# Pacing of the sync engine's tile loads in the second mixture-of-experts layer

A Trainium2 kernel in raw Bass, reviewed for correctness before it was run.

## The reference

~~~python
import numpy as np
import jax
import jax.numpy as jnp
def _softmax(x, axis=-1):
    return jax.nn.softmax(x, axis=axis)
def _gelu(x):
    return jax.nn.gelu(x, approximate=True)
def _silu(x):
    return jax.nn.silu(x)
def _sigmoid(x):
    return jax.nn.sigmoid(x)
def _layernorm(x, axis=-1, eps=1e-05):
    m = jnp.mean(x, axis=axis, keepdims=True)
    v = jnp.var(x, axis=axis, keepdims=True)
    return (x - m) / jnp.sqrt(v + eps)
def _scatter_add(tgt, idx, src, axis=0):
    return tgt.at[idx].add(src)
def _segment_sum(src, seg, n):
    return jax.ops.segment_sum(src, seg, n)
kernel_name = 'mk_adj_ffn_d2_adj_r2_13e86f'
def setup_inputs(seed: int=0):
    np.random.seed(seed)
    _w = jnp.asarray
    def _rec_inputs():
        import jax
        import jax.numpy as jnp
        _gk = jax.random.key(seed)
        x = -0.0002928 + 1 * jax.random.normal(jax.random.fold_in(_gk, 1), (128, 128, 128), jnp.float32)
        _w = (1.0 + jnp.arange(128, dtype=jnp.float32)) ** (-0.5)
        _w = _w / _w.mean()
        _pij = jnp.clip(0.03125 * _w[:, None] * _w[None, :], 0.0, 1.0)
        _a = jax.random.uniform(jax.random.fold_in(_gk, 2), (128, 128)) < _pij
        adj = _a.astype(jnp.int32)
        return (x, adj)
    x, adj = _rec_inputs()
    def _L0_gnn_setup():
        import jax, jax.numpy as jnp
        import numpy as np
        NEG_BIG = -9000000000000000.0
        key = jax.random.key(seed)
        k1, k2, k3, k4 = jax.random.split(key, 4)
        bs, N, Fin, Fout = (8, 1024, 128, 128)
        x = jax.random.normal(k1, (bs, N, Fin), dtype=jnp.float32)
        adj = jax.random.randint(k2, (N, N), 0, 2, dtype=jnp.int32)
        W = jax.random.normal(k3, (Fin, Fout), dtype=jnp.float32) * (1.414 / np.sqrt(Fin))
        a = jax.random.normal(k4, (2 * Fout, 1), dtype=jnp.float32) * 0.1
        return {'x': x, 'adj': adj, 'W': W, 'a': a}
    _L0_gnn_all = _L0_gnn_setup()
    _L0_gnn_in = {k: v for k, v in _L0_gnn_all.items() if k in ('W', 'a')}
    del _L0_gnn_all
    def _L0_ffn_setup():
        import jax, jax.numpy as jnp
        import numpy as np
        E = 8
        K = 2
        D = 128
        H = 256
        DOUT = 128
        EPS = 1e-05
        key = jax.random.key(seed)
        ks = jax.random.split(key, 9)
        s = 0.02
        return {'x': jax.random.normal(ks[0], (4, 4096, D), jnp.float32), 'gamma': 1.0 + 0.05 * jax.random.normal(ks[1], (D,), jnp.float32), 'beta': 0.05 * jax.random.normal(ks[2], (D,), jnp.float32), 'Wr': 0.01 * jax.random.normal(ks[3], (D, E), jnp.float32), 'br': jnp.zeros((E,), jnp.float32), 'W1': s * jax.random.normal(ks[4], (E, D, H), jnp.float32), 'b1': s * jax.random.normal(ks[5], (E, H), jnp.float32), 'W2': s * jax.random.normal(ks[6], (E, H, DOUT), jnp.float32), 'b2': s * jax.random.normal(ks[7], (E, DOUT), jnp.float32)}
    _L0_ffn_all = _L0_ffn_setup()
    _L0_ffn_in = {k: v for k, v in _L0_ffn_all.items() if k in ('gamma', 'beta', 'Wr', 'br', 'W1', 'b1', 'W2', 'b2')}
    del _L0_ffn_all
    def _L1_gnn_setup():
        import jax, jax.numpy as jnp
        import numpy as np
        IN_F = 128
        OUT_F = 128
        ALPHA = 0.01
        NEG_INF = -1000000000.0
        key = jax.random.key(seed)
        k_inp, k_adj, k_W, k_a = jax.random.split(key, 4)
        inp = jax.random.normal(k_inp, (8, 1024, IN_F), dtype=jnp.float32)
        adj = jax.random.randint(k_adj, (1024, 1024), 0, 2, dtype=jnp.int32)
        gain = 1.414
        lim_W = gain * np.sqrt(6.0 / (IN_F + OUT_F))
        W = jax.random.uniform(k_W, (IN_F, OUT_F), minval=-lim_W, maxval=lim_W, dtype=jnp.float32)
        lim_a = gain * np.sqrt(6.0 / (2 * OUT_F + 1))
        a = jax.random.uniform(k_a, (2 * OUT_F, 1), minval=-lim_a, maxval=lim_a, dtype=jnp.float32)
        return {'inp': inp, 'adj': adj, 'W': W, 'a': a}
    _L1_gnn_all = _L1_gnn_setup()
    _L1_gnn_in = {k: v for k, v in _L1_gnn_all.items() if k in ('W', 'a')}
    del _L1_gnn_all
    def _L1_ffn_setup():
        import jax, jax.numpy as jnp
        import numpy as np
        B, K, D = (256, 16, 128)
        E = 32
        H = int(D * 0.25)
        key = jax.random.key(seed)
        ks = jax.random.split(key, 7)
        d_rs = D ** (-0.5)
        h_rs = H ** (-0.5)
        x = jax.random.normal(ks[0], (B, K, D), dtype=jnp.float32)
        router_w = jax.random.uniform(ks[1], (E, D), jnp.float32, -d_rs, d_rs)
        router_b = jax.random.uniform(ks[2], (E,), jnp.float32, -d_rs, d_rs)
        W1 = jax.random.uniform(ks[3], (E, D, H), jnp.float32, -h_rs, h_rs)
        b1 = jax.random.uniform(ks[4], (E, H), jnp.float32, -h_rs, h_rs)
        W2 = jax.random.uniform(ks[5], (E, H, D), jnp.float32, -d_rs, d_rs)
        b2 = jax.random.uniform(ks[6], (E, D), jnp.float32, -d_rs, d_rs)
        return {'x': x, 'router_w': router_w, 'router_b': router_b, 'W1': W1, 'b1': b1, 'W2': W2, 'b2': b2}
    _L1_ffn_all = _L1_ffn_setup()
    _L1_ffn_in = {k: v for k, v in _L1_ffn_all.items() if k in ('router_w', 'router_b', 'W1', 'b1', 'W2', 'b2')}
    del _L1_ffn_all
    return {'x': x, 'adj': adj, 'L0_gnn_W': _L0_gnn_in['W'], 'L0_gnn_a': _L0_gnn_in['a'], 'L0_ffn_gamma': _L0_ffn_in['gamma'], 'L0_ffn_beta': _L0_ffn_in['beta'], 'L0_ffn_Wr': _L0_ffn_in['Wr'], 'L0_ffn_br': _L0_ffn_in['br'], 'L0_ffn_W1': _L0_ffn_in['W1'], 'L0_ffn_b1': _L0_ffn_in['b1'], 'L0_ffn_W2': _L0_ffn_in['W2'], 'L0_ffn_b2': _L0_ffn_in['b2'], 'L1_gnn_W': _L1_gnn_in['W'], 'L1_gnn_a': _L1_gnn_in['a'], 'L1_ffn_router_w': _L1_ffn_in['router_w'], 'L1_ffn_router_b': _L1_ffn_in['router_b'], 'L1_ffn_W1': _L1_ffn_in['W1'], 'L1_ffn_b1': _L1_ffn_in['b1'], 'L1_ffn_W2': _L1_ffn_in['W2'], 'L1_ffn_b2': _L1_ffn_in['b2']}
def reference(x, adj, L0_gnn_W, L0_gnn_a, L0_ffn_gamma, L0_ffn_beta, L0_ffn_Wr, L0_ffn_br, L0_ffn_W1, L0_ffn_b1, L0_ffn_W2, L0_ffn_b2, L1_gnn_W, L1_gnn_a, L1_ffn_router_w, L1_ffn_router_b, L1_ffn_W1, L1_ffn_b1, L1_ffn_W2, L1_ffn_b2):
    import jax
    import jax.numpy as jnp
    def _L0_gnn_ref(x, adj, W, a):
        import jax, jax.numpy as jnp
        import numpy as np
        NEG_BIG = -9000000000000000.0
        alpha = 0.2
        h = jnp.matmul(x, W)
        Fout = h.shape[-1]
        a1, a2 = (a[:Fout, 0], a[Fout:, 0])
        s1 = jnp.einsum('bnf,f->bn', h, a1)
        s2 = jnp.einsum('bnf,f->bn', h, a2)
        e = jax.nn.leaky_relu(s1[:, :, None] + s2[:, None, :], negative_slope=alpha)
        attention = jnp.where(adj[None, :, :] > 0, e, NEG_BIG)
        attention = jax.nn.softmax(attention, axis=-1)
        h_prime = jnp.matmul(attention, h)
        return jax.nn.elu(h_prime)
    def _L0_ffn_ref(x, gamma, beta, Wr, br, W1, b1, W2, b2):
        import jax, jax.numpy as jnp
        import numpy as np
        E = 8
        K = 2
        D = 128
        H = 256
        DOUT = 128
        EPS = 1e-05
        mu = jnp.mean(x, axis=-1, keepdims=True)
        var = jnp.mean(jnp.square(x - mu), axis=-1, keepdims=True)
        xn = (x - mu) * jax.lax.rsqrt(var + EPS) * gamma + beta
        logits = jnp.einsum('bsd,de->bse', xn, Wr) + br
        top_vals, top_idx = jax.lax.top_k(logits, K)
        w = jax.nn.softmax(top_vals, axis=-1)
        w_full = jnp.einsum('bsk,bske->bse', w, jax.nn.one_hot(top_idx, E, dtype=w.dtype))
        y = jnp.zeros(x.shape[:-1] + (DOUT,), x.dtype)
        for e in range(E):
            h = jax.nn.gelu(jnp.einsum('bsd,dh->bsh', xn, W1[e]) + b1[e], approximate=False)
            y_e = jnp.einsum('bsh,hd->bsd', h, W2[e]) + b2[e]
            y = y + y_e * w_full[..., e, None]
        return y
    def _L1_gnn_ref(inp, adj, W, a):
        import jax, jax.numpy as jnp
        import numpy as np
        IN_F = 128
        OUT_F = 128
        ALPHA = 0.01
        NEG_INF = -1000000000.0
        h = jnp.matmul(inp, W)
        a1 = a[:OUT_F, 0]
        a2 = a[OUT_F:, 0]
        e_src = jnp.einsum('bnf,f->bn', h, a1)
        e_dst = jnp.einsum('bnf,f->bn', h, a2)
        e = jax.nn.leaky_relu(e_src[:, :, None] + e_dst[:, None, :], negative_slope=ALPHA)
        e = jnp.where(adj[None, :, :] == 0, NEG_INF, e)
        attention = jax.nn.softmax(e, axis=-1)
        h_prime = jnp.matmul(attention, h)
        return jax.nn.relu(h_prime)
    def _L1_ffn_ref(x, router_w, router_b, W1, b1, W2, b2):
        import jax, jax.numpy as jnp
        import numpy as np
        B, K, D = (256, 16, 128)
        E = 32
        H = int(D * 0.25)
        xf = x.reshape(-1, D)
        logits = xf @ router_w.T + router_b
        idx = jnp.argmax(logits, axis=-1)
        w1t = jnp.take(W1, idx, axis=0)
        h = jnp.einsum('nd,ndh->nh', xf, w1t) + jnp.take(b1, idx, axis=0)
        h = jax.nn.relu(h)
        w2t = jnp.take(W2, idx, axis=0)
        out = jnp.einsum('nh,nhd->nd', h, w2t) + jnp.take(b2, idx, axis=0)
        out = jax.nn.relu(out)
        return out.reshape(x.shape)
    x = x + _L0_gnn_ref(_layernorm(x, axis=-1), adj, L0_gnn_W, L0_gnn_a)
    x = x + _L0_ffn_ref(_layernorm(x, axis=-1), L0_ffn_gamma, L0_ffn_beta, L0_ffn_Wr, L0_ffn_br, L0_ffn_W1, L0_ffn_b1, L0_ffn_W2, L0_ffn_b2)
    x = x + _L1_gnn_ref(_layernorm(x, axis=-1), adj, L1_gnn_W, L1_gnn_a)
    x = x + _L1_ffn_ref(_layernorm(x, axis=-1), L1_ffn_router_w, L1_ffn_router_b, L1_ffn_W1, L1_ffn_b1, L1_ffn_W2, L1_ffn_b2)
    return x
_drawn_inputs = setup_inputs
def setup_inputs(seed=0):
    import zlib
    import numpy as np
    out = dict(_drawn_inputs(seed))
    spreads = {'L0_ffn_br': (0.0, 0.268)}
    factors = {'L0_ffn_gamma': 8.0,
     'L0_ffn_beta': 8.0,
     'L0_ffn_Wr': 3.211,
     'L0_ffn_b1': 8.0,
     'L0_ffn_b2': 3.821,
     'L1_ffn_b1': 7.033,
     'L1_ffn_b2': 2.816}
    for name, (base, spread) in spreads.items():
        noise = np.random.default_rng([zlib.crc32(name.encode()), seed]).standard_normal(out[name].shape)
        drawn = base * np.exp(spread * noise) if base else spread * noise
        out[name] = jnp.asarray(drawn.astype(out[name].dtype))
    for name, factor in factors.items():
        out[name] = (out[name] * factor).astype(out[name].dtype)
    return out
~~~

## The kernel before

This version passed the check below.

Parts that the change does not touch are left out, as marked.

~~~python
from contextlib import ExitStack
import concourse.bass as bass
from concourse import mybir
F32 = mybir.dt.float32
BF16 = mybir.dt.bfloat16
I32 = mybir.dt.int32
U32 = mybir.dt.uint32
ALU = mybir.AluOpType
ACT = mybir.ActivationFunctionType
AX = mybir.AxisListType
P = 128
NGRAPH = 128
G = 4
T = G * P
NG = NGRAPH // G
NTOK = NGRAPH * P
E0, H0 = 8, 256
E1, H1 = 32, 32
EPS = 1e-5
SLOPE = (0.2, 0.01)
MASKED = -(2.0 ** 100)
REGION = NTOK + 2 * P
NB = (E0 * (E0 - 1) // 2, E1)
NTILE = (NTOK // P + NB[0] - 1, NTOK // P + NB[1])
QUADS = NTILE[1] // 4
SECOND = {i: i - 2 for i in range(3, QUADS + 2)}
SECOND[1] = 0
DUMMY = (NB[0] // 2 * REGION, NB[1] // 2 * REGION)
ROW = 132
WLO, WHI, RS, ID = 128, 129, 130, 131
RA = ROW
NOWHERE = 1 << 20
EW = H0 + 2
PW = 2 * EW
VW = H1 + 1 + P
XW = P + 1
TWOS = [(t, 2) for t in range(0, NTILE[0] - 1, 2)] + [(t, 1) for t in range(NTILE[0] // 2 * 2, NTILE[0])]
OF_TILE = [(j, t - a) for j, (a, k) in enumerate(TWOS) for t in range(a, a + k)]
NX, NS, ND = 7, 10, 4
APART = 6
def first_of_two(n):
    return 0 if n % NS < (n - APART) % NS else 1
BATCH = [[(2 * b, 2) for b in range(NG // 2)] for l in range(2)]
ORDER = [(l * NG + g, k) for l in range(2) for g, k in BATCH[l]]
OF_GROUP = {g + d: b for b, (g, k) in enumerate(ORDER) for d in range(k)}
LAST = {g + k - 1: b for b, (g, k) in enumerate(ORDER)}
# ... lines 47 to 52 left out
PART = [[{parts(b)[p]: b for b in range(len(ORDER)) if ORDER[b][0] // NG == l} for p in range(4)] for l in range(2)]
RB = 4 * G
LOGITS = (T - G * E0, T - G * E1)
def program(nc, x, adj, W_0, a_0, gamma, beta, Wr, br, W1_0, b1_0, W2_0, b2_0,
            W_1, a_1, rw, rb, W1_1, b1_1, W2_1, b2_1, out):
    with ExitStack() as ctx:
        def sb(name, shape, dt=F32):
            return ctx.enter_context(nc.sbuf_tensor(name, shape, dt))
        sems = {}
        def sem(name):
            if name not in sems:
                sems[name] = ctx.enter_context(nc.semaphore(name))
# ... lines 65 to 68 left out
        bank = [ctx.enter_context(nc.psum_tensor(f"bank{i}", [P, T], F32)) for i in range(8)]
        TP, XP, HB, SM = bank[0], bank[1], bank[4], bank[7]
        SB, AB = bank[2:4], bank[5:7]
        xs0 = nc.dram_tensor("xs0", [DUMMY[0] + P, ROW], F32, kind="Internal").ap()
        xs1 = nc.dram_tensor("xs1", [DUMMY[1] + P, ROW], F32, kind="Internal").ap()
        xs = (xs0, xs1)
        x2d = nc.dram_tensor("x2d", [NTOK, XW], F32, kind="Internal").ap()
        wpd = nc.dram_tensor("wpd", [NB[0] * P, PW], F32, kind="Internal").ap()
        orow = out.rearrange("g t f -> (g t) f")
        xg = (x.rearrange("(n g) t f -> n t g f", g=G), x2d.rearrange("(n g t) f -> n t g f", g=G, t=P))
        ident = sb("ident", [P, P])
        identb = sb("identb", [P, P], BF16)
        onesb = sb("onesb", [P, P], BF16)
        below = sb("below", [P, P], BF16)
        cmat = sb("cmat", [P, P])
        eps = sb("eps", [P, 2, 2 * G])
        eps1 = sb("eps1", [P, G])
        powers = sb("powers", [P, E0])
        codes = sb("codes", [P, NB[0]])
        neghalf = sb("neghalf", [P, 2 * G])
        mask = [sb(f"mask{l}", [P, P], BF16) for l in range(2)]
        wraw = [sb(f"wraw{l}", [P, P + 2]) for l in range(2)]
        wcat = [sb(f"wcat{l}", [P, P]) for l in range(2)]
        wa1 = [sb(f"wa1_{l}", [P, P]) for l in range(2)]
        wa2 = [sb(f"wa2_{l}", [P, P]) for l in range(2)]
        gcol = sb("gcol", [P, 1])
        gk = sb("gk", [P, 1])
        bcol = sb("bcol", [P, 1])
        b1row = sb("b1row", [E0 * 2, P])
        b1t = sb("b1t", [E0 * 2, P])
        bdiag = sb("bdiag", [P, E0 * 2, E0 * 2])
        wr_sb = sb("wr_sb", [P, E0])
        wrg = sb("wrg", [P, E0])
        wrc = [sb("wrc0", [P, E0]), sb("wrc1", [P, E1])]
        cl = [sb("cl0", [P, E0]), sb("cl1", [P, E1])]
        brrow = sb("brrow", [P, E0])
        rw_row = sb("rw_row", [E1, P])
        rwT = sb("rwT", [P, E1])
        w1c = sb("w1c", [P, E0, EW])
        w2s = sb("w2s", [P, E0 * H0])
        b2s = sb("b2s", [P, E0 * P])
        vt = sb("vt", [P, E1, VW])
        revi = sb("revi", [P, E1], I32)
        rev = sb("rev", [P, E1])
        iotai = sb("iotai", [P, E1 + 1], I32)
        iota = sb("iota", [P, E1 + 1])
        tcoli = sb("tcoli", [P, 2], I32)
        tcol = sb("tcol", [P, 2])
        regi = sb("regi", [P, E1 // 2], I32)
        regf = sb("regf", [P, E1 // 2])
        first = [sb(f"first{l}", [P, NB[l] // 2, 2]) for l in range(2)]
        sgn = sb("sgn", [P, E1 // 2, 2])
        shift = sb("shift", [P, E1 // 2, 2])
        pad = sb("pad", [P, ROW])
        xb = [sb(f"xb{s}", [P, G, XW]) for s in range(NX)]
        xs_ = sb("xs_", [P, G, P])
        xT = sb("xT", [P, T])
        x1T = sb("x1T", [P, T])
        st = sb("st", [P, 2 * G, 6])
        dm = sb("dm", [P, 2 * G])
        sm = sb("sm", [P, 2 * G])
        qm = sb("qm", [P, 2 * G])
        var = sb("var", [P, 2 * G])
        mv = sb("mv", [P, G, 2])
        ve = sb("ve", [P, 2 * G])
        hg = [sb(f"hg{s}", [P, T]) for s in range(3)]
        nmax = sb("nmax", [P, G])
        nm = sb("nm", [P, G])
        p1 = sb("p1", [P, G, P])
        p2 = sb("p2", [P, G, P])
        pm = sb("pm", [P, G, P])
        pt = sb("pt", [P, T])
        rsum = sb("rsum", [P, G])
        rinv = [sb(f"rinv{s}", [P, G]) for s in range(3)]
        ee = sb("ee", [P, G, P])
        rl = sb("rl", [P, G, P])
        qq = sb("qq", [P, G, P])
        staged = sb("staged", [P, NS, G, ROW + 1])
        stag = [staged[:, s, :, :] for s in range(NS)]
        lgb = sb("lgb", [P, 2 * G * E1])
        lg = sb("lg", [P, 2 * G * E1])
        la = sb("la", [P, 2 * G * E1])
        lk = sb("lk", [P, 2 * G * E1])
        ma = sb("ma", [P, RB])
        mb = sb("mb", [P, RB])
        k1 = sb("k1", [P, RB])
        k2 = sb("k2", [P, RB])
        sd = sb("sd", [P, RB])
        hd = sb("hd", [P, RB])
        th = sb("th", [P, RB])
        ka = sb("ka", [P, RB])
        oh = sb("oh", [P, RB * NB[0]], BF16)
        base = [sb(f"base{s}", [P, E1]) for s in range(2)]
        pos = sb("pos", [P, RB * NB[0]])
        posoh = sb("posoh", [P, RB * NB[0]])
        dst = [sb(f"dst{s}", [P, RB], U32) for s in range(ND)]
        cnt = sb("cnt", [P, E1])
        cnti = sb("cnti", [P, E1], I32)
        ntsh = sb("ntsh", [P, E1], I32)
        cum = [sb(f"cum{s}", [P, 2 * E1]) for s in range(2)]
        ge = sb("ge", [P, 2, E1])
        gc = sb("gc", [P, 2, E1])
        bk = sb("bk", [P, 2])
        start = sb("start", [P, 2])
        off = sb("off", [P, 2])
        ohb = sb("ohb", [P, 2, E1])
        rb_ = sb("rb_", [P, E1])
        rbs = sb("rbs", [P, 2])
        sgs = sb("sgs", [P, 2])
        ta = sb("ta", [P, 2])
        tb = sb("tb", [P, 2])
        tc = sb("tc", [P, 2])
        td = sb("td", [P, 2])
        fillf = sb("fillf", [P, E1])
        filli = [sb(f"filli{l}", [P, E1], I32) for l in range(2)]
        tabf = [sb(f"tabf{l}", [P, 4, 2]) for l in range(2)]
        tab = [sb(f"tab{l}", [8, P], I32) for l in range(2)]
        hqT = [sb(f"hqT{s}", [H1 + 1, T]) for s in range(2)]
        with ExitStack() as early:
            def raw(name, shape, dt=F32):
                return early.enter_context(nc.sbuf_tensor(name, shape, dt))
            adj_i = raw("adj_i", [P, P], I32)
            adj_f = raw("adj_f", [P, P])
            arow = raw("arow", [P, 2, 2, P])
            wprod = raw("wprod", [P, 2, 2, P])
            w1raw = raw("w1raw", [P, E0 * H0])
            w1g = raw("w1g", [P, E0 * H0])
            b2raw = raw("b2raw", [P, E0 * P])
            v1raw = raw("v1raw", [P, E1 * H1])
        NXI, NW, NO = 20, 6, 14
        with ExitStack() as first_mixture:
            def fm(name, shape):
                return first_mixture.enter_context(nc.sbuf_tensor(name, shape, F32))
            xi = [fm(f"xi{s}", [P, ROW]) for s in range(NXI)]
            wt = [fm(f"wt{s}", [P, PW]) for s in range(NW)]
            xn = [fm(f"xn{s}", [P, P]) for s in range(2)]
            xnT = [fm(f"xnT{s}", [P, P]) for s in range(2)]
            hT = [fm(f"hT{s}", [P, 4, P]) for s in range(2)]
            xr = [fm(f"xr{s}", [P, P]) for s in range(3)]
            ya = [fm(f"ya{s}", [P, P]) for s in range(2)]
            ob = fm("ob", [P, NO, XW])
            st2 = [fm(f"st2_{s}", [P, 6]) for s in range(2)]
            mv2 = [fm(f"mv2_{s}", [P, 2, 2]) for s in range(2)]
            ve2 = fm("ve2", [P, 2])
        TX = [bank[0][:, 0:P], bank[1][:, 0:P]]
        HID = [bank[2][:, :].rearrange("p (j s) -> p j s", j=4), bank[3][:, :].rearrange("p (j s) -> p j s", j=4)]
        YB = [bank[4][:, 0:2 * P], bank[5][:, 0:2 * P]]
        NXQ, NOQ, NVQ = 12, 8, 5
        xq = [sb(f"xq{s}", [P, G, ROW]) for s in range(NXQ)]
        xnq = sb("xnq", [P, G, P])
        xnqT = sb("xnqT", [P, T])
        vq = [sb(f"vq{s}", [P, G, H1 + 1]) for s in range(NVQ)]
        oq = [sb(f"oq{s}", [P, G, P]) for s in range(NOQ)]
        TQ, HQ, YQ = bank[0], bank[1:3], bank[3:5]
        def numbers(engine, ap, top):
            return nc.values_load_multi_w_load_instructions(
                ap, engines=[engine], min_val=0, max_val=top,
                skip_runtime_bounds_check_because="the table is made from counts of rows")[1]
        def column(engine, l, k, t, top):
            n = min(8, NTILE[l] - t)
            return numbers(engine, tab[l][2 * k + t // P:2 * k + t // P + 1, t % P:t % P + n], top)
        def rows_out(t):
            j = OF_TILE[t][0]
            return sem(f"x2_out{j % 8}"), 16 * sum(TWOS[a][1] for a in range(j % 8, j + 1, 8))
        vflat = vt[:, :, :].rearrange("p e c -> p (e c)")
        def g4(t):
            return t[:, :].rearrange("p (g f) -> p g f", g=G)
        block = ctx.enter_context(nc.Block())
        @block.sync
        def _(sp):
            def const(name, dst_, src):
                sp.dma_start(dst_, src).then_inc(sem(name), 16)
            def load(n):
                l, g = divmod(n, NG)
                after(sp, "x1", n - NX)
                sp.dma_start(xb[n % NX][:, :, 0:(P, XW)[l]], xg[l][g]).then_inc(sem(f"x_in{n % NX}"), 16)
            def fills(l, half):
                sp.wait_ge(sem("fill_row"), l + 1)
                for r in numbers(mybir.EngineType.SP, filli[l][0:1, 16 * half:min(16 * half + 16, NB[l])], DUMMY[l] - P):
                    sp.dma_start(xs[l][bass.ds(r, P), :], pad[:, :]).then_inc(sem(f"filled{l}"), 16)
            def scattered(l):
                for s in range(NS):
                    uses = sum(1 for n in range((l + 1) * NG) if n % NS == s)
                    sp.wait_ge(sem(f"scattered{s}"), 16 * G * uses)
                sp.wait_ge(sem(f"filled{l}"), 16 * (NB[l] + 1))
            load(0)
            const("graph_in", wraw[0][:, 0:P], W_0)
            const("graph_in", wraw[1][:, 0:P], W_1)
            for l, a in enumerate((a_0, a_1)):
                const("graph_in", arow[:, l, :, :], a.rearrange("(o k f) u -> o k (f u)", o=1, k=2).broadcast_to([P, 2, P]))
            const("adj_in", adj_i[:, :], adj)
            load(1)
            const("route_in", gcol[:, :], gamma.rearrange("(p u) -> p u", u=1))
            const("route_in", bcol[:, :], beta.rearrange("(p u) -> p u", u=1))
            const("route_in", wr_sb[:, :], Wr)
            const("route_in", brrow[:, :], br.rearrange("(u e) -> u e", u=1).broadcast_to([P, E0]))
            const("route_in", rw_row[:, :], rw)
            const("route_in", cl[1][:, :], rb.rearrange("(u e) -> u e", u=1).broadcast_to([P, E1]))
            const("w1_in", w1raw[:, :].rearrange("p (e h) -> p e h", e=E0), W1_0.rearrange("e d h -> d e h"))
            const("w1_in", b1row[:, :], b1_0.rearrange("e (c p) -> (e c) p", c=2))
            for n in range(2, NX):
                load(n)
            for c in range(2):
                const("w2_in", w2s[:, c * E0 * P:(c + 1) * E0 * P].rearrange("p (e d) -> p e d", e=E0),
                      W2_0[:, c * P:(c + 1) * P, :].rearrange("e p d -> p e d"))
            const("b2_in", b2raw[:, :], b2_0.rearrange("(u e) d -> u (e d)", u=1).broadcast_to([P, E0 * P]))
            const("v_in", v1raw[:, :].rearrange("p (e h) -> p e h", e=E1), W1_1.rearrange("e d h -> d e h"))
            sp.wait_ge(sem("vt_zero"), 1)
            const("v2_in", vt[0:H1, :, H1 + 1:VW], W2_1.rearrange("e h d -> h e d"))
            const("v2_in", vt[H1:H1 + 1, :, H1 + 1:VW], b2_1.rearrange("(u e) d -> u e d", u=1))
            sp.dma_start(vt[0:H1, :, H1], b1_1.rearrange("e h -> h e"), allow_slow_non_contiguous=True).then_inc(sem("v2_in"), 16)
            sp.wait_ge(sem("pad"), 2)
            for l in range(2):
                sp.dma_start(xs[l][DUMMY[l]:DUMMY[l] + P, :], pad[:, :]).then_inc(sem(f"filled{l}"), 16)
            pairs = [(a, b) for a in range(E0) for b in range(a + 1, E0)]
            for n in range(NX, NG):
                load(n)
                if n == NX + 1:
                    sp.wait_ge(sem("w1c"), 1)
                    sp.wait_ge(sem("spare"), 4)
                for k in range(max(2 * (n - NX - 1), 0), min(2 * (n - NX - 1) + 2, len(pairs))):
                    for h in range(2):
                        sp.dma_start(wpd[k * P:(k + 1) * P, h * EW:(h + 1) * EW],
                                     w1c[:, pairs[k][h], :]).then_inc(sem("wpd"), 16)
            fills(0, 0)
            scattered(0)
            sp.wait_ge(sem("wpd"), 16 * 2 * len(pairs))
            sp.wait_ge(sem("table"), 1)
            for t in range(NTILE[0]):
                if t >= NXI:
                    sp.wait_ge(*rows_out(t - NXI))
                if t % 8 == 0:
                    row = column(mybir.EngineType.SP, 0, 0, t, DUMMY[0])
                    wrow = column(mybir.EngineType.SP, 0, 1, t, (NB[0] - 1) * P)
                sp.dma_start(xi[t % NXI][:, :], xs0[bass.ds(row[t % 8], P), :]).then_inc(sem(f"tile_in{t % NXI}"), 16)
                after(sp, "gelu", t - NW)
                sp.dma_start(wt[t % NW][:, :], wpd[bass.ds(wrow[t % 8], P), :]).then_inc(sem(f"wt_in{t % NW}"), 16)
            for t in range(NTILE[0] - 15, NTILE[0], 2):
                sp.wait_ge(*rows_out(t))
            for n in range(NG, 2 * NG):
                load(n)
            fills(1, 0)
            scattered(1)
            sp.wait_ge(sem("table"), 2)
            for t in range(NTILE[1]):
                j, q = divmod(t, 4)
                if q == 0 and j >= NXQ:
                    sp.wait_ge(sem(f"stored{(j - NXQ) % NOQ}"), 16 * G * ((j - NXQ) // NOQ + 1))
                if t % 8 == 0:
                    row = column(mybir.EngineType.SP, 1, 0, t, DUMMY[1])
                sp.dma_start(xq[j % NXQ][:, q, :], xs1[bass.ds(row[t % 8], P), :]).then_inc(sem(f"tile_in{j % NXQ}"), 16)
            for s in range(NOQ):
                uses = sum(1 for j in range(QUADS) if j % NOQ == s)
                sp.wait_ge(sem(f"stored{s}"), 16 * G * uses)
        @block.gpsimd
        def _(pool):
            pool.memset(ident[:, :], 0.0).then_inc(sem("zeroed"), 1)
            pool.wait_ge(sem("zeroed"), 1)
            pool.affine_select(out=ident[:, :], in_=ident[:, :], compare_op=ALU.not_equal, fill=1.0, base=0,
                               pattern=[[-1, P]], channel_multiplier=1).then_inc(sem("ident"), 1)
            pool.memset(neghalf[:, :], -0.5)
            for h in range(2):
                pool.memset(eps[:, h, h * G:(h + 1) * G], EPS)
                pool.memset(eps[:, h, (1 - h) * G:(2 - h) * G], EPS * EPS / (1.0 + EPS))
            pool.memset(eps1[:, :], EPS).then_inc(sem("eps"), 1)
            def spreads(l, i):
                n = l * NG + i
                enters, leaves = l == 0 and i + 1 < NG, i >= 5
                h = first_of_two(n + 1)
                after(pool, "moments", n + 1)
                if enters:
                    after(pool, "xn_g", n + 1 - NS)
                if leaves:
                    m = n - 5
                    s = m % NS
                    if m >= NS:
                        pool.wait_ge(sem(f"scattered{s}"), 16 * G * (m // NS))
                after(pool, "rstd", n)
                own = slice(0, 2 * G) if enters and leaves else slice(h * G, (h + 1) * G) if enters else slice((1 - h) * G, (2 - h) * G)
                e = eps[:, h, own] if l == 0 else eps1[:, :]
                v = var[:, own] if l == 0 else mv[:, :, 1]
                pool.tensor_tensor(ve[:, own], v, e, ALU.add).then_inc(sem("var_eps"), 1)
                after(pool, "var_eps", n + 1)
                if enters and leaves:
                    low, high = sorted([(n + 1) % NS, s])
                    column_ = [RA, RS] if low != s else [RS, RA]
                    (whole, half, row) = staged[:, low:high + 1:high - low, :, RS].ap
                    lower = staged[:, low, :, column_[0]]
                    to = bass.AP(tensor=lower.tensor, offset=lower.offset,
                                 ap=[list(whole), [half[0] + column_[1] - column_[0], 2], list(row)])
                    pool.tensor_tensor(to, ve[:, :].rearrange("p (h g) -> p h g", h=2),
                                       neghalf[:, :].rearrange("p (h g) -> p h g", h=2), ALU.pow).then_inc(sem("rstd"), 1)
                else:
                    to = stag[(n + 1) % NS][:, :, RA] if enters else stag[s][:, :, RS]
                    pool.tensor_tensor(to, ve[:, own], neghalf[:, own], ALU.pow).then_inc(sem("rstd"), 1)
                if leaves:
                    pool.iota(stag[s][:, :, ID].bitcast(I32), pattern=[[P, G]], base=T * (i - 5),
                              channel_multiplier=1).then_inc(sem("ids"), 1)
            pool.wait_ge(sem("eps"), 1)
            spreads(0, -1)
            for e in range(E0):
                pool.memset(powers[:, e:e + 1], 2.0 ** (E0 - 1 - e))
            for k, (a, b) in enumerate((a, b) for a in range(E0) for b in range(a + 1, E0)):
                pool.memset(codes[:, k:k + 1], 2.0 ** (E0 - 1 - a) + 2.0 ** (E0 - 1 - b))
            pool.iota(revi[:, :], pattern=[[-1, E1]], base=E1, channel_multiplier=0)
            pool.iota(iotai[:, :], pattern=[[1, E1 + 1]], base=0, channel_multiplier=0)
            pool.iota(tcoli[:, :], pattern=[[P, 2]], base=0, channel_multiplier=1)
            pool.iota(regi[:, :], pattern=[[REGION, E1 // 2]], base=0, channel_multiplier=0).then_inc(sem("iotas"), 1)
            pool.memset(onesb[:, :], 1.0).then_inc(sem("onesb"), 1)
            pool.memset(pad[:, :], 0.0).then_inc(sem("pad"), 1)
            pool.wait_ge(sem("onesb"), 1)
            pool.affine_select(out=below[:, :], in_=onesb[:, :], compare_op=ALU.is_gt, fill=0.0, base=0,
                               pattern=[[1, P]], channel_multiplier=-1)
            pool.wait_ge(sem("pad"), 1)
            pool.memset(pad[:, ID:ID + 1].bitcast(I32), NOWHERE).then_inc(sem("pad"), 1)
            pool.memset(vt[:, :, :], 0.0).then_inc(sem("vt_zero"), 1)
            def scatter(n, half):
                l, g = divmod(n, NG)
                s, b = n % NS, OF_GROUP[n]
                after(pool, "dst", b)
                after(pool, "ids", n)
                for q in (2 * half, 2 * half + 1):
                    c = (n - ORDER[b][0]) * G + q
                    pool.indirect_dma_start(out=xs[l], out_offset=bass.IndirectOffsetOnAxis(ap=dst[b % ND][:, c:c + 1], axis=0),
                                            in_=stag[s][:, q, 0:ROW], in_offset=None).then_inc(sem(f"scattered{s}"), 16)
            def graph_layer(l):
                leave = {}
                step = 0
                for g, k in BATCH[l]:
                    for d in range(k):
                        step = max(step + 1, parts(OF_GROUP[l * NG + g])[3])
                        leave[step] = g + d
                for i in range(max(leave) + 1):
                    if (0, 5)[l] <= i < NG + 5:
                        spreads(l, i)
                    if l == 0 and i == 3:
                        pool.wait_ge(sem("b2_in"), 16)
                        pool.tensor_scalar(b2s[:, :], b2raw[:, :], -1.0, None, ALU.add).then_inc(sem("b2_less"), 1)
                    if i in leave:
                        scatter(l * NG + leave[i], 0)
                        scatter(l * NG + leave[i], 1)
            graph_layer(0)
            def rows_leave(j, half):
                a, k = TWOS[j]
                after(pool, "x2_rstd", j)
                for t in range(a + half, min(a + half + 1, a + k)):
                    pool.indirect_dma_start(out=x2d, out_offset=bass.IndirectOffsetOnAxis(ap=xi[t % NXI][:, ID:ID + 1].bitcast(U32), axis=0),
                                            in_=ob[:, t % NO, :], in_offset=None, bounds_check=NTOK - 1,
                                            oob_is_err=False).then_inc(sem(f"x2_out{j % 8}"), 16)
            for j in range(len(TWOS) + 1):
                if j < len(TWOS):
                    a, k = TWOS[j]
                    after(pool, "ob", a + k - 1)
                    after(pool, "x2_rstd", j - 1)
                    pool.tensor_tensor(ve2[:, 0:k], mv2[j % 2][:, 0:k, 1], eps[:, 0, 0:k], ALU.add).then_inc(sem("x2_ve"), 1)
                if j > 0:
                    rows_leave(j - 1, 0)
                if j < len(TWOS):
                    after(pool, "x2_ve", j)
                    pool.tensor_tensor(ob[:, a % NO:a % NO + k, P], ve2[:, 0:k], neghalf[:, 0:k], ALU.pow).then_inc(sem("x2_rstd"), 1)
                if j > 0:
                    rows_leave(j - 1, 1)
            graph_layer(1)
            for j in range(QUADS):
                after(pool, "oq", j)
                for q in range(4):
                    pool.indirect_dma_start(out=orow, out_offset=bass.IndirectOffsetOnAxis(
                        ap=xq[j % NXQ][:, q, ID:ID + 1].bitcast(U32), axis=0),
                        in_=oq[j % NOQ][:, q, :], in_offset=None, bounds_check=NTOK - 1,
                        oob_is_err=False).then_inc(sem(f"stored{j % NOQ}"), 16)
        @block.vector
        def _(dve):
            links = [0]
            def link(op):
                op.then_inc(sem("link"), 1)
                links[0] += 1
                dve.wait_ge(sem("link"), links[0])
            def settled():
                dve.wait_ge(sem("link"), links[0])
            def mark(op):
                op.then_inc(sem("link"), 1)
                links[0] += 1
                return op
            def stats(half, src):
                for q in range(G):
                    last = dve.bn_stats(st[:, half * G + q, :], src[:, q, 0:P])
                mark(last)
            def stats1(m):
                for q in range(G):
                    last = dve.bn_stats(st[:, q, :], stag[m % NS][:, q, 0:P])
                link(last)
                after(dve, "var_eps", m + APART - 1)
                for q in range(G):
                    last = dve.bn_aggr(mv[:, q, :], st[:, q, :])
                last.then_inc(sem("moments"), 1)
            def spread_parts(i):
                enters, leaves = i + 1 < NG, i >= 5
                h = first_of_two(i + 1)
                own = slice(0, 2 * G) if enters and leaves else slice(h * G, (h + 1) * G) if enters else slice((1 - h) * G, (2 - h) * G)
                def one():
                    settled()
                    mark(dve.tensor_tensor(dm[:, own], st[:, own, 1], st[:, own, 4], ALU.subtract))
                    mark(dve.tensor_tensor(sm[:, own], st[:, own, 2], st[:, own, 5], ALU.add))
                def two():
                    settled()
                    mark(dve.scalar_tensor_tensor(qm[:, own], dm[:, own], 0.25, dm[:, own], ALU.mult, ALU.mult))
                def three():
                    settled()
                    after(dve, "var_eps", i)
                    dve.scalar_tensor_tensor(var[:, own], sm[:, own], 1.0 / P, qm[:, own], ALU.mult, ALU.add).then_inc(sem("moments"), 1)
                return one, two, three
            dve.wait_ge(sem("x_in0"), 16)
            stats(first_of_two(0), xb[0])
            for part in spread_parts(-1):
                part()
            dve.wait_ge(sem("graph_in"), 16 * 4)
            dve.wait_ge(sem("ident"), 1)
            dve.tensor_scalar(cmat[:, :], ident[:, :], -1.0 / P, None, ALU.add)
            for l in range(2):
                w = wraw[l][:, 0:P].unsqueeze(1).broadcast_to([P, 2, P])
                link(dve.tensor_tensor(wprod[:, l, :, :], w, arow[:, l, :, :], ALU.mult))
                last = dve.reduce_sum(wraw[l][:, P:P + 2], wprod[:, l, :, :], AX.X)
            last.then_inc(sem("wraw"), 1)
            dve.wait_ge(sem("adj_in"), 16)
            link(dve.tensor_copy(adj_f[:, :], adj_i[:, :]))
            dve.tensor_scalar(mask[0][:, :], adj_f[:, :], 0.0, MASKED, ALU.is_le, ALU.mult)
# ... lines 495 to 580 left out
            def logits(n):
                E = (E0, E1)[n // NG]
# ... lines 583 to 598 left out
            def first0(b, k):
                E = E0
                L = ge3(lg, k, E)
                link(dve.tensor_tensor(L, ge3(lgb, k, E), rows(cl[0], k, E), ALU.add))
                best(L, k, E, powers, ma, k1)
            def second0(b, k):
                E = E0
                L = ge3(lg, k, E)
# ... lines 607 to 619 left out
            def route1(b, k):
                E = E1
# ... lines 622 to 625 left out
            def places(b):
                g, k = ORDER[b]
                l, w = g // NG, k * G
                B = NB[l]
# ... lines 630 to 654 left out
            def tile_table(l):
                B = NB[l]
                end = base[len(BATCH[0]) % 2 if l == 0 else len(ORDER) % 2][:, 0:B]
                f = first[l][:, :, :].rearrange("p a b -> p (a b)")
                s = sgn[:, :, :].rearrange("p a b -> p (a b)")[:, 0:B]
# ... lines 660 to 705 left out
            def graph_layer(l):
                at = 0 if l == 0 else len(BATCH[0])
                for i in range(NG + 8):
                    n = l * NG + i
# ... lines 710 to 766 left out
            def scaled(t):
                dve.wait_ge(sem(f"tile_in{t % NXI}"), 16 * (t // NXI + 1))
                after(dve, "xn_ps", t - 2)
                dve.tensor_scalar(xn[t % 2][:, :], xi[t % NXI][:, 0:P], xi[t % NXI][:, RS:RS + 1], None,
                                  ALU.mult).then_inc(sem("xn"), 1)
            experts = [[], []]
            def biased(t, h):
                if t % 8 == 0:
                    experts[h] = column(mybir.EngineType.DVE, 0, 2 + h, t, (E0 - 1) * P)
                if h == 1:
                    after(dve, "biased", 2 * t)
                to, x = xr[t % 3][:, :], xi[t % NXI]
                dve.scalar_tensor_tensor(to, b2s[:, bass.ds(experts[h][t % 8], P)], x[:, (WLO, WHI)[h]:(WLO, WHI)[h] + 1],
                                         x[:, 0:P] if h == 0 else to, ALU.mult, ALU.add).then_inc(sem("biased"), 1)
            scaled(0)
            dve.wait_ge(sem("b2_less"), 1)
            for i in range(NTILE[0] + 5):
                if i + 1 < NTILE[0]:
                    scaled(i + 1)
                if i < NTILE[0]:
                    t = i
                    after(dve, "xn_ps", t)
# ... lines 789 to 795 left out
                t = i - 4
                s = t % NXI
                if 0 <= t < NTILE[0]:
                    after(dve, "l2", t)
                    if t >= NO:
                        dve.wait_ge(*rows_out(t - NO))
                    after(dve, "biased", 2 * t + 1)
                    dve.scalar_tensor_tensor(ya[t % 2][:, :], YB[t % 2][:, 0:P], xi[s][:, WLO:WLO + 1], xr[t % 3][:, :],
                                             ALU.mult, ALU.add).then_inc(sem("ya"), 1)
                if 0 <= i - 3 < NTILE[0]:
                    biased(i - 3, 0)
                if 0 <= t < NTILE[0]:
                    after(dve, "ya", t)
                    dve.scalar_tensor_tensor(ob[:, t % NO, 0:P], YB[t % 2][:, P:2 * P], xi[s][:, WHI:WHI + 1], ya[t % 2][:, :],
                                             ALU.mult, ALU.add).then_inc(sem("l2_read"), 1)
                if 0 <= i - 3 < NTILE[0]:
                    biased(i - 3, 1)
                if i >= 5:
# ... lines 814 to 820 left out
            for i in range(QUADS + 2):
                j = i
                if j < QUADS:
                    dve.wait_ge(sem(f"tile_in{j % NXQ}"), 16 * (len(range(j % NXQ, NTILE[0], NXI)) + 4 * (j // NXQ + 1)))
                    after(dve, "xq_ps", j - 1)
                    dve.tensor_tensor(xnq[:, :, :], xq[j % NXQ][:, :, 0:P],
                                      xq[j % NXQ][:, :, RS:RS + 1].broadcast_to([P, G, P]), ALU.mult).then_inc(sem("xnq"), 1)
                j = SECOND.get(i, -1)
                if j >= 0:
                    after(dve, "yq", j)
                    if j >= NOQ:
                        dve.wait_ge(sem(f"stored{j % NOQ}"), 16 * 4 * (j // NOQ))
                    dve.scalar_tensor_tensor(oq[j % NOQ][:, :, :], YQ[j % 2][:, :].rearrange("p (g f) -> p g f", g=G), 0.0, xq[j % NXQ][:, :, 0:P], ALU.max,
                                             ALU.add).then_inc(sem("oq"), 1)
        @block.scalar
        def _(act):
# ... lines 837 to 847 left out
            def graph_layer(l):
                for i in range(NG + 8):
# ... lines 850 to 858 left out
                    if 0 <= i - 2 < NG:
# ... lines 860 to 862 left out
                        S = g4(SB[m % 2])
# ... lines 864 to 907 left out
            fills(0)
            for t in range(NTILE[0]):
                after(act, "l1", t)
                after(act, "l2", t - 2)
# ... lines 912 to 949 left out
        def _(pe):
# ... lines 951 to 990 left out
            def graph_layer(l):
                E = (E0, E1)[l]
                B = NB[l]
                for i in range(NG + 8):
                    n = l * NG + i
                    if 0 <= i - 1 < NG:
# ... lines 997 to 1010 left out
                        S = SB[m % 2]
# ... lines 1012 to 1043 left out
                    if 0 <= i - 5 < NG:
                        m = n - 5
                        after(pe, "x1T", m)
                        after(pe, "lg", m - 1)
                        after(pe, "ranks_read", max([b for r, b in PART[l][2].items() if r < i], default=l * len(BATCH[0]) - 1))
                        if m == 0:
                            pe.wait_ge(sem("wrc"), 1)
# ... lines 1051 to 1077 left out
            pe.wait_ge(sem("w2_in"), 16 * 2)
            for i in range(NTILE[0] + 3):
                if i < NTILE[0]:
                    t = i
                    after(pe, "xn", t)
                    after(pe, "xnT", t - 2)
                    pe.transpose(TX[t % 2], xn[t % 2][:, :], ident[:, :]).then_inc(sem("xn_ps"), 1)
                if 0 <= i - 1 < NTILE[0]:
                    t = i - 1
                    pe.wait_ge(sem(f"wt_in{t % NW}"), 16 * (t // NW + 1))
# ... lines 1088 to 1136 left out
_INS = ["x", "adj", "L0_gnn_W", "L0_gnn_a", "L0_ffn_gamma", "L0_ffn_beta", "L0_ffn_Wr", "L0_ffn_br", "L0_ffn_W1",
        "L0_ffn_b1", "L0_ffn_W2", "L0_ffn_b2", "L1_gnn_W", "L1_gnn_a", "L1_ffn_router_w", "L1_ffn_router_b",
        "L1_ffn_W1", "L1_ffn_b1", "L1_ffn_W2", "L1_ffn_b2"]
def kernel(**inputs):
# ... lines 1141 to 1145 left out
    for name in _INS:
        a = np.ascontiguousarray(inputs[name])
        arrays[f"in_{name}"] = a
        args.append(nc.dram_tensor(f"in_{name}", a.shape, mybir.dt.from_np(a.dtype), kind="ExternalInput").ap())
    o = nc.dram_tensor("out", [NGRAPH, P, P], F32, kind="ExternalOutput").ap()
# ... lines 1151 to 1154 left out
~~~

## The change

The sync engine loads the 160 sorted tiles of the second mixture layer into a ring of twelve four-tile buffers. The change limits how far it runs ahead. From the ninth tile on, it waits until the tile two places back has landed before it starts the next load, so about two loads are queued at a time. The count for that wait comes from the existing `tile_in` semaphores: the first mixture's uses, plus earlier rounds of the ring, plus the tile's place in its quad.

~~~diff
--- before.py
+++ after.py
@@ -250,8 +250,11 @@
                 for s in range(NS):
                     uses = sum(1 for n in range((l + 1) * NG) if n % NS == s)
                     sp.wait_ge(sem(f"scattered{s}"), 16 * G * uses)
                 sp.wait_ge(sem(f"filled{l}"), 16 * (NB[l] + 1))
+            def landed(t):
+                j, q = divmod(t, 4)
+                sp.wait_ge(sem(f"tile_in{j % NXQ}"), 16 * (len(range(j % NXQ, NTILE[0], NXI)) + 4 * (j // NXQ) + q + 1))
             load(0)
             const("graph_in", wraw[0][:, 0:P], W_0)
             const("graph_in", wraw[1][:, 0:P], W_1)
             for l, a in enumerate((a_0, a_1)):
@@ -315,8 +318,10 @@
                 if q == 0 and j >= NXQ:
                     sp.wait_ge(sem(f"stored{(j - NXQ) % NOQ}"), 16 * G * ((j - NXQ) // NOQ + 1))
                 if t % 8 == 0:
                     row = column(mybir.EngineType.SP, 1, 0, t, DUMMY[1])
+                if t >= 8:
+                    landed(t - 2)
                 sp.dma_start(xq[j % NXQ][:, q, :], xs1[bass.ds(row[t % 8], P), :]).then_inc(sem(f"tile_in{j % NXQ}"), 16)
             for s in range(NOQ):
                 uses = sum(1 for j in range(QUADS) if j % NOQ == s)
                 sp.wait_ge(sem(f"stored{s}"), 16 * G * uses)
~~~

## The check

The check is the build for the chip, then a run in the instruction-level simulator with its race detector on. The run must end, and the outputs must be finite and agree with the reference within bounds. The ways it can end:

A. it passes
B. a data race: two accesses to the same memory (SBUF, PSUM or DRAM) that nothing orders, a PSUM bank conflict among them
C. a semaphore race: a wait that different increments can meet, or an increment or clear that is not ordered with a wait and can change what the wait sees
D. deadlock or hang: instructions wait on each other for ever, whether the build finds the cycle, the simulator stops, or the run times out
E. NaN or inf turns up in an output or on the way
F. wrong values: finite, but they differ from the reference by more than the check allows
G. a read of memory that was never written or still holds another tile's data, or an access out of bounds
H. the build refuses the kernel: no space, an operand or instruction that the hardware rules do not allow, or a check of the builder such as low-precision accumulation
I. the chip stops the program with an error

## The review, before the run

**What changed.** Only the sync engine's instruction stream changes. It gains `landed(t - 2)` before each load with `t >= 8`. No address, shape, dtype or arithmetic changes, and no increment is added or removed.

**Base of the count.** `NTILE` is (155, 160) and `QUADS` is 40. In the first mixture `tile_in{s}` gets 16 per tile with `t % 20 == s`. `len(range(j % NXQ, NTILE[0], NXI))` is therefore 8 for every s from 0 to 11. Each earlier round of the ring adds four DMAs, matching `4 * (j // NXQ)`. The formula agrees with the consumer's wait in the vector engine, `4 * (j // NXQ + 1)`, when q is 3.

**Data in `xq`.**
- The vector engine still waits for all four loads of a quad before it reads `xq[j % NXQ]`.
- Reuse of a slot is still guarded by `stored{(j - NXQ) % NOQ}` at `16 * G * (...)`, a full count.
- The new wait guards no data; it only paces. A data race or wrong values would need one of the old waits to be weakened, and none is.

**Deadlock.** `landed(t - 2)` waits on a load already issued by the same engine. That load depends on nothing later. The threshold never exceeds what has been issued, so the wait ends.

**Registers.** `row` is loaded every eight tiles before the new wait. Earlier loads that used the old registers have already been issued. The local `j, q` in `landed` do not disturb the loop's own.

**Which increments can meet the new wait.** This is the place that deserves the least trust. The four loads of a quad share one semaphore, and load t-1 is already issued when the wait for t-2 executes.
- t = 8 calls `landed(6)`: semaphore `tile_in1`, threshold 16·(8+2+1) = 176. Loads 4, 5, 6 and 7 have all been issued with no wait between them, so the semaphore can climb from 128 to 192. Loads 4, 5 and 7 reach 176 without load 6.
- t = 9 calls `landed(7)`: threshold 192, the full count of the quad. This is unambiguous.
- t = 10 calls `landed(8)`: `tile_in2`, threshold 144. Loads 8 and 9 are both in flight, with range 128 to 160. Load 9 alone, or half of each, reaches 144.
- t = 11 calls `landed(9)`: threshold 160 with load 10 also issued. Load 8 was not proved complete by the previous wait. Any two of 8, 9 and 10 suffice.
- t = 12 calls `landed(10)`: threshold 176 with load 11 issued. This is ambiguous again.

So three waits in four name a partial count while a further load on the same semaphore is outstanding. Being on one queue does not help. The Trainium skill's page "DMA: Bandwidth & Descriptors" says that completion is not first-in-first-out per issuing engine. It also says that two DMAs in flight on one semaphore can fill each other's count.

The visible older waits avoid this. `graph_in`, `wpd`, `filled`, `scattered`, `stored`, `x2_out` and the consumer side of `tile_in` all wait for a total, with the next use held back until that total is seen. `rows_out` counts the whole pair even when asked for its first tile. The new wait is the first of the visible ones to stop in the middle of a group.

**What could let it pass.** The wait protects no memory, so a detector that looks only at data accesses would stay silent. So would one that treats loads of one queue as finishing in order. Neither is likely in a check that examines semaphore waits themselves.

**Other checks.** Nothing new is read before it is written. The `tile_in` semaphores peak at 16·(8+16) = 384, as before. The extra instructions are plain waits that the builder accepts elsewhere.

Chances: A 0.17, B 0.02, C 0.76, D 0.02, E 0.00, F 0.01, G 0.01, H 0.01, I 0.00.

Forecast: C

## The result

The version failed with a semaphore race.

~~~text
SemaphoreRace: SP (I-33684) waits for semaphore $137 tile_in1 >= 176, which can be met by SP (I-3051) (incremented it to 144), SP (I-3056) (incremented it to 160), SP (I-3061) (incremented it to 176) and also by SP (I-3056) (incremented it to 160), SP (I-3061) (incremented it to 176), SP (I-3066) (incremented it to 192): on hardware the wait may pass after either.
~~~

## The repair

A later version passed the same check. Against the failing version:

~~~diff
--- before.py
+++ after.py
@@ -245,21 +245,18 @@
             def fills(l, half):
                 sp.wait_ge(sem("fill_row"), l + 1)
                 for r in numbers(mybir.EngineType.SP, filli[l][0:1, 16 * half:min(16 * half + 16, NB[l])], DUMMY[l] - P):
                     sp.dma_start(xs[l][bass.ds(r, P), :], pad[:, :]).then_inc(sem(f"filled{l}"), 16)
             def scattered(l):
                 for s in range(NS):
                     uses = sum(1 for n in range((l + 1) * NG) if n % NS == s)
                     sp.wait_ge(sem(f"scattered{s}"), 16 * G * uses)
                 sp.wait_ge(sem(f"filled{l}"), 16 * (NB[l] + 1))
-            def landed(t):
-                j, q = divmod(t, 4)
-                sp.wait_ge(sem(f"tile_in{j % NXQ}"), 16 * (len(range(j % NXQ, NTILE[0], NXI)) + 4 * (j // NXQ) + q + 1))
             load(0)
             const("graph_in", wraw[0][:, 0:P], W_0)
             const("graph_in", wraw[1][:, 0:P], W_1)
             for l, a in enumerate((a_0, a_1)):
                 const("graph_in", arow[:, l, :, :], a.rearrange("(o k f) u -> o k (f u)", o=1, k=2).broadcast_to([P, 2, P]))
             const("adj_in", adj_i[:, :], adj)
             load(1)
             const("route_in", gcol[:, :], gamma.rearrange("(p u) -> p u", u=1))
             const("route_in", bcol[:, :], beta.rearrange("(p u) -> p u", u=1))
@@ -313,20 +310,18 @@
             fills(1, 0)
             scattered(1)
             sp.wait_ge(sem("table"), 2)
             for t in range(NTILE[1]):
                 j, q = divmod(t, 4)
                 if q == 0 and j >= NXQ:
                     sp.wait_ge(sem(f"stored{(j - NXQ) % NOQ}"), 16 * G * ((j - NXQ) // NOQ + 1))
                 if t % 8 == 0:
                     row = column(mybir.EngineType.SP, 1, 0, t, DUMMY[1])
-                if t >= 8:
-                    landed(t - 2)
                 sp.dma_start(xq[j % NXQ][:, q, :], xs1[bass.ds(row[t % 8], P), :]).then_inc(sem(f"tile_in{j % NXQ}"), 16)
             for s in range(NOQ):
                 uses = sum(1 for j in range(QUADS) if j % NOQ == s)
                 sp.wait_ge(sem(f"stored{s}"), 16 * G * uses)
         @block.gpsimd
         def _(pool):
             pool.memset(ident[:, :], 0.0).then_inc(sem("zeroed"), 1)
             pool.wait_ge(sem("zeroed"), 1)
             pool.affine_select(out=ident[:, :], in_=ident[:, :], compare_op=ALU.not_equal, fill=1.0, base=0,
@@ -398,20 +393,22 @@
                                             in_=stag[s][:, q, 0:ROW], in_offset=None).then_inc(sem(f"scattered{s}"), 16)
             def graph_layer(l):
                 leave = {}
                 step = 0
                 for g, k in BATCH[l]:
                     for d in range(k):
                         step = max(step + 1, parts(OF_GROUP[l * NG + g])[3])
                         leave[step] = g + d
                 for i in range(max(leave) + 1):
-                    if (0, 5)[l] <= i < NG + 5:
+                    if (0, 5)[l] <= i < NG + 5 - 2 * l:
                         spreads(l, i)
+                    if l == 1 and NG + 2 <= i < NG + 4:
+                        spreads(l, i + 1)
                     if l == 0 and i == 3:
                         pool.wait_ge(sem("b2_in"), 16)
                         pool.tensor_scalar(b2s[:, :], b2raw[:, :], -1.0, None, ALU.add).then_inc(sem("b2_less"), 1)
                     if i in leave:
                         scatter(l * NG + leave[i], 0)
                         scatter(l * NG + leave[i], 1)
             graph_layer(0)
             def rows_leave(j, half):
                 a, k = TWOS[j]
~~~

## Which parts matter

Each of these was run through the same check:

- only the part of the repair at lines 322 to 323 (from `if t >= 8:`) of the failing version: passed the check
- only the part of the repair at lines 407 to 409 (from `if (0, 5)[l] <= i < NG + 5:`) of the failing version: failed with a semaphore race, as before

## Why

The fault is the new call and the count inside its helper:

`if t >= 8:`
`landed(t - 2)`
`... 4 * (j // NXQ) + q + 1))`

The four loads of a quad all increment one semaphore, because `tile_in{j % NXQ}` depends on j and not on q. Unless q is 3, the term `q + 1` asks for part of a quad, and by then at least one further load of the same quad has been issued on the same semaphore.

The message can be tied to one trip. `NTILE[0]` is 128 + 27 = 155, so `len(range(1, 155, 20))` is 8. On `tile_in1`, a threshold of 176 needs `4 * (j // NXQ) + q + 1` = 3, which means j = 1 and q = 2. That is `landed(6)`, called at t = 8. For j = 13 the threshold is already at least 208.

The order on the sync engine is as follows:

- After the first mixture `tile_in1` stands at 8 · 16 = 128.
- At t = 4, 5, 6 and 7 loads 4 to 7 are issued, with no wait between them since `t >= 8` is false. In program order they take the semaphore to 144, 160, 176 and 192.
- At t = 8 the engine waits for 176. Any three of the four loads supply the 48 that are missing.

The tool names the two sets with loads 4, 5, 6 and with loads 5, 6, 7 (increments to 144, 160, 176 and to 160, 176, 192). Under the second set load 4 has not landed, although the wait was meant to say how far the loads had come. The vector engine's own wait on this quad does not help, because it does not order the sync engine's loads.

By the same count, the waits at t = 10, 11 and 12 (`landed(8)`, `landed(9)`, `landed(10)`, thresholds 144, 160, 176 on `tile_in2`) are ambiguous too. Only the trips whose t - 2 has q = 3 ask for a full quad. The tool printed only the first case, so the others rest on arithmetic.

The part of the repair that removes the two lines `if t >= 8:` and `landed(t - 2)` passed the check when run alone. It is therefore the whole repair. Once the call is gone, deleting `def landed(t)` only tidies away an unused helper; that run passed with the helper still defined. The edit to the `spreads` schedule on the pool engine, run alone, failed with the same kind of race. It has nothing to do with the fault.

Removing the wait is a cure and does not merely quiet the checker. The wait protected no buffer. Reuse of `xq` is held by `stored{(j - NXQ) % NOQ}`, and the vector engine reads a quad only after `4 * (j // NXQ + 1)`, the full count. The pacing is given up with it.

If pacing is wanted, two forms follow from the same arithmetic. One calls `landed(t - 2)` only where `t % 4 == 1`, so that it always asks for a quad's full count. The other gives each load in flight its own semaphore. Both are not run. What the pacing would gain or cost in time is not shown.

## On a chip

The wait could pass early on a chip: the Trainium skill's page "DMA: Bandwidth & Descriptors" says that completion is not first-in-first-out per issuing engine and that two transfers sharing a semaphore can fill each other's count. No wrong data should follow here, because in the visible code the readers of `xq` are held by the vector engine's full-quad wait and reuse by the `stored` wait; only the pacing would be looser than written. This rests on that page and on the code; no chip run is shown.

## The review in hindsight

The review was right in both letter and place. The deciding step was to list which loads are already issued at each trip and compare that with the threshold: "t = 8 calls `landed(6)`: semaphore `tile_in1`, threshold 16·(8+2+1) = 176", with loads 4 to 7 all outstanding. The tool reported exactly that semaphore and value.

The review's example set leaves out load 6, while the tool's second set leaves out load 4. Both are three of the same four loads, so the argument is the same.

It also separated two questions that are easily merged: whether the new wait guards any memory, and whether its count has one meaning. It answered no to the first and still forecast a semaphore race on the second. There is no real flaw to name.

## What to carry to other kernels

When a wait is added on an existing DMA semaphore, list every increment, from any engine, that can have been issued on that semaphore before the wait passes. If more are outstanding than the threshold needs, and the extra ones were not held back until the counted ones had landed, different transfers can meet it, even when one engine issued them all in order. Wait for the total of a group whose next use is held back until that total is seen, or give each transfer in flight its own semaphore. A wait that only paces and protects no data is still checked this way.
